# Layer-1 output biases moved from a Pool pre-add on the residual into the PE projection accumulation groups, with shorter PE warm-up runs

A Trainium2 kernel in raw Bass, reviewed for correctness before it was run.

## The reference

~~~python
import numpy as np
import jax
import jax.numpy as jnp
def _softmax(x, axis=-1):
    return jax.nn.softmax(x, axis=axis)
def _gelu(x):
    return jax.nn.gelu(x, approximate=True)
def _silu(x):
    return jax.nn.silu(x)
def _sigmoid(x):
    return jax.nn.sigmoid(x)
def _layernorm(x, axis=-1, eps=1e-05):
    m = jnp.mean(x, axis=axis, keepdims=True)
    v = jnp.var(x, axis=axis, keepdims=True)
    return (x - m) / jnp.sqrt(v + eps)
def _scatter_add(tgt, idx, src, axis=0):
    return tgt.at[idx].add(src)
def _segment_sum(src, seg, n):
    return jax.ops.segment_sum(src, seg, n)
kernel_name = 'mk_seq_preln_d1_jaxref_r8_a54337'
def setup_inputs(seed: int=0):
    np.random.seed(seed)
    _w = jnp.asarray
    def _L0_attn_setup():
        import jax, jax.numpy as jnp
        import numpy as np
        DEPTH = 2
        DIM = 128
        SDIM = 32
        B = 32
        S = 64
        EPS = 1e-05
        def _run_selective_scan(x, Wd, bd, Wi, bi, A_log, Wo, bo):
            delta = jax.nn.softplus(jnp.einsum('bsd,dn->bsn', x, Wd) + bd)
            u = jnp.einsum('bsd,dn->bsn', x, Wi) + bi
            decay = jnp.exp(-delta * jax.nn.softplus(A_log))
            drive = delta * u
            def step(h, t):
                d, g = t
                h = d * h + g
                return (h, h)
            h0 = jnp.zeros((x.shape[0], Wd.shape[1]), x.dtype)
            final, hs = jax.lax.scan(step, h0, (decay.swapaxes(0, 1), drive.swapaxes(0, 1)))
            hs = hs.swapaxes(0, 1)
            y = jnp.einsum('bsn,nd->bsd', hs, Wo) + bo
            return (y, final)
        def _reference_tuple_inner(shot_embeddings, Wd, bd, Wi, bi, A_log, Wo, bo, Ws, bs, gamma, beta):
            hidden = shot_embeddings
            class_state = None
            for l in range(Wd.shape[0]):
                hidden, state = _run_selective_scan(hidden, Wd[l], bd[l], Wi[l], bi[l], A_log[l], Wo[l], bo[l])
                class_state = jnp.einsum('bn,nd->bd', state, Ws[l]) + bs[l]
                hidden = hidden + class_state[:, None, :]
            pooled = class_state + hidden.mean(axis=1)
            mu = pooled.mean(axis=-1, keepdims=True)
            var = pooled.var(axis=-1, keepdims=True)
            class_repr = (pooled - mu) / jnp.sqrt(var + EPS) * gamma + beta
            return (class_repr, hidden)
        key = jax.random.key(seed)
        ks = jax.random.split(key, 10)
        sc = 0.02
        return {'shot_embeddings': jax.random.normal(ks[0], (B, S, DIM), jnp.float32), 'Wd': jax.random.normal(ks[1], (DEPTH, DIM, SDIM), jnp.float32) * sc, 'bd': jnp.zeros((DEPTH, SDIM), jnp.float32), 'Wi': jax.random.normal(ks[2], (DEPTH, DIM, SDIM), jnp.float32) * sc, 'bi': jnp.zeros((DEPTH, SDIM), jnp.float32), 'A_log': jax.random.normal(ks[3], (DEPTH, SDIM), jnp.float32), 'Wo': jax.random.normal(ks[4], (DEPTH, SDIM, DIM), jnp.float32) * sc, 'bo': jnp.zeros((DEPTH, DIM), jnp.float32), 'Ws': jax.random.normal(ks[5], (DEPTH, SDIM, DIM), jnp.float32) * sc, 'bs': jnp.zeros((DEPTH, DIM), jnp.float32), 'gamma': jnp.ones((DIM,), jnp.float32), 'beta': jnp.zeros((DIM,), jnp.float32)}
    _L0_attn_in = _L0_attn_setup()
    def _L0_ffn_setup():
        import jax, jax.numpy as jnp
        import numpy as np
        B, S, D, O, E, K = (2, 256, 128, 128, 8, 2)
        key = jax.random.key(seed)
        ks = jax.random.split(key, 6)
        def w(k, shape, fan_in):
            return jax.random.normal(k, shape, jnp.float32) * fan_in ** (-0.5)
        return {'x': jax.random.normal(ks[0], (B, S, D), jnp.float32), 'gate_w': w(ks[1], (E, D), D), 'gate_b': jnp.zeros((E,), jnp.float32), 'w1': w(ks[2], (E, D, O), D), 'b1': jnp.zeros((E, O), jnp.float32), 'w2': w(ks[3], (E, O, O), O), 'b2': jnp.zeros((E, O), jnp.float32), 'w3': w(ks[4], (E, O, O), O), 'b3': jnp.zeros((E, O), jnp.float32)}
    _L0_ffn_in = _L0_ffn_setup()
    _d = {'L0_attn_shot_embeddings': _L0_attn_in['shot_embeddings'], 'L0_attn_Wd': _L0_attn_in['Wd'], 'L0_attn_bd': _L0_attn_in['bd'], 'L0_attn_Wi': _L0_attn_in['Wi'], 'L0_attn_bi': _L0_attn_in['bi'], 'L0_attn_A_log': _L0_attn_in['A_log'], 'L0_attn_Wo': _L0_attn_in['Wo'], 'L0_attn_bo': _L0_attn_in['bo'], 'L0_attn_Ws': _L0_attn_in['Ws'], 'L0_attn_bs': _L0_attn_in['bs'], 'L0_attn_gamma': _L0_attn_in['gamma'], 'L0_attn_beta': _L0_attn_in['beta'], 'L0_ffn_gate_w': _L0_ffn_in['gate_w'], 'L0_ffn_gate_b': _L0_ffn_in['gate_b'], 'L0_ffn_w1': _L0_ffn_in['w1'], 'L0_ffn_b1': _L0_ffn_in['b1'], 'L0_ffn_w2': _L0_ffn_in['w2'], 'L0_ffn_b2': _L0_ffn_in['b2'], 'L0_ffn_w3': _L0_ffn_in['w3'], 'L0_ffn_b3': _L0_ffn_in['b3']}
    _x0 = _d['L0_attn_shot_embeddings']
    _d['L0_attn_shot_embeddings'] = jax.random.normal(jax.random.fold_in(jax.random.key(seed), 1), (4, 512, 128), dtype=_x0.dtype)
    del _x0
    return _d
def reference(L0_attn_shot_embeddings, L0_attn_Wd, L0_attn_bd, L0_attn_Wi, L0_attn_bi, L0_attn_A_log, L0_attn_Wo, L0_attn_bo, L0_attn_Ws, L0_attn_bs, L0_attn_gamma, L0_attn_beta, L0_ffn_gate_w, L0_ffn_gate_b, L0_ffn_w1, L0_ffn_b1, L0_ffn_w2, L0_ffn_b2, L0_ffn_w3, L0_ffn_b3):
    def _L0_attn_ref(shot_embeddings, Wd, bd, Wi, bi, A_log, Wo, bo, Ws, bs, gamma, beta):
        import jax, jax.numpy as jnp
        import numpy as np
        DEPTH = 2
        DIM = 128
        SDIM = 32
        B = 32
        S = 64
        EPS = 1e-05
        def _run_selective_scan(x, Wd, bd, Wi, bi, A_log, Wo, bo):
            delta = jax.nn.softplus(jnp.einsum('bsd,dn->bsn', x, Wd) + bd)
            u = jnp.einsum('bsd,dn->bsn', x, Wi) + bi
            decay = jnp.exp(-delta * jax.nn.softplus(A_log))
            drive = delta * u
            def step(h, t):
                d, g = t
                h = d * h + g
                return (h, h)
            h0 = jnp.zeros((x.shape[0], Wd.shape[1]), x.dtype)
            final, hs = jax.lax.scan(step, h0, (decay.swapaxes(0, 1), drive.swapaxes(0, 1)))
            hs = hs.swapaxes(0, 1)
            y = jnp.einsum('bsn,nd->bsd', hs, Wo) + bo
            return (y, final)
        def _reference_tuple_inner(shot_embeddings, Wd, bd, Wi, bi, A_log, Wo, bo, Ws, bs, gamma, beta):
            hidden = shot_embeddings
            class_state = None
            for l in range(Wd.shape[0]):
                hidden, state = _run_selective_scan(hidden, Wd[l], bd[l], Wi[l], bi[l], A_log[l], Wo[l], bo[l])
                class_state = jnp.einsum('bn,nd->bd', state, Ws[l]) + bs[l]
                hidden = hidden + class_state[:, None, :]
            pooled = class_state + hidden.mean(axis=1)
            mu = pooled.mean(axis=-1, keepdims=True)
            var = pooled.var(axis=-1, keepdims=True)
            class_repr = (pooled - mu) / jnp.sqrt(var + EPS) * gamma + beta
            return (class_repr, hidden)
        return _reference_tuple_inner(shot_embeddings, Wd, bd, Wi, bi, A_log, Wo, bo, Ws, bs, gamma, beta)[1]
    def _L0_ffn_ref(x, gate_w, gate_b, w1, b1, w2, b2, w3, b3):
        import jax, jax.numpy as jnp
        import numpy as np
        B, S, D, O, E, K = (2, 256, 128, 128, 8, 2)
        probs = jax.nn.softmax(x @ gate_w.T + gate_b, axis=-1)
        _, topi = jax.lax.top_k(probs, K)
        onehot = jax.nn.one_hot(topi, E, dtype=probs.dtype)
        cw = jnp.einsum('bske,bsk->bse', onehot, probs[..., :K])
        out = jnp.zeros(x.shape[:2] + (O,), x.dtype)
        for e in range(E):
            h = jax.nn.relu(x @ w1[e] + b1[e])
            h = jax.nn.relu(h @ w2[e] + b2[e])
            h = h @ w3[e] + b3[e]
            out = out + cw[..., e:e + 1] * h
        return out
    x = L0_attn_shot_embeddings
    x = x + _L0_attn_ref(_layernorm(x, axis=-1), L0_attn_Wd, L0_attn_bd, L0_attn_Wi, L0_attn_bi, L0_attn_A_log, L0_attn_Wo, L0_attn_bo, L0_attn_Ws, L0_attn_bs, L0_attn_gamma, L0_attn_beta)
    x = x + _L0_ffn_ref(_layernorm(x, axis=-1), L0_ffn_gate_w, L0_ffn_gate_b, L0_ffn_w1, L0_ffn_b1, L0_ffn_w2, L0_ffn_b2, L0_ffn_w3, L0_ffn_b3)
    return x
_drawn_inputs = setup_inputs
def setup_inputs(seed=0):
    import zlib
    import numpy as np
    out = dict(_drawn_inputs(seed))
    spreads = {'L0_attn_bd': (0.0, 2.0),
     'L0_attn_bi': (0.0, 0.1),
     'L0_attn_bo': (0.0, 0.1),
     'L0_attn_bs': (0.0, 0.1),
     'L0_attn_gamma': (1.0, 0.2),
     'L0_attn_beta': (0.0, 0.1),
     'L0_ffn_gate_b': (0.0, 0.1),
     'L0_ffn_b1': (0.0, 0.744),
     'L0_ffn_b2': (0.0, 0.517),
     'L0_ffn_b3': (0.0, 0.353)}
    factors = {'L0_attn_Wd': 30.323}
    for name, (base, spread) in spreads.items():
        noise = np.random.default_rng([zlib.crc32(name.encode()), seed]).standard_normal(out[name].shape)
        drawn = base * np.exp(spread * noise) if base else spread * noise
        out[name] = jnp.asarray(drawn.astype(out[name].dtype))
    for name, factor in factors.items():
        out[name] = (out[name] * factor).astype(out[name].dtype)
    return out
~~~

## The kernel before

This version passed the check below.

Parts that the change does not touch are left out, as marked.

~~~python
from contextlib import ExitStack
import concourse.bass as bass
from concourse import mybir
F32 = mybir.dt.float32
F16 = mybir.dt.float16
ALU = mybir.AluOpType
ACT = mybir.ActivationFunctionType
AX = mybir.AxisListType
P = 128
B, S, D = 4, 512, 128
N = 32
L = 2
E = 8
J = S // P
ITEMS = J * E
EPS = 1e-5
WARM = (9, 8)
AHEAD = 2
LAG2, LAG3 = 2, 4
DEPTH = 4
NORM_ACT, NORM_POOL, NORM_VECTOR = ((0,), (0, 1)), ((3,), (2, 3)), (1, 2)
GROUPS = ((0, 1), (1, J))
POOL_L2 = [(0, 2, 4, 5, 6, 7), (0, 1, 2, 4, 6), (0, 2, 4, 6)]
GSTEPS = 18
CAP = 20.0
FAR = -1e30
R_BO, R_BS, R_BD, R_BI, R_A = 0, L, 2 * L, 3 * L, 4 * L
ROWS_SCAN = 5 * L
R_B1, R_B2, R_GW = ROWS_SCAN, ROWS_SCAN + E, ROWS_SCAN + 2 * E
ROWS_FFN = 3 * E
ROWS = ROWS_SCAN + ROWS_FFN
def program(nc, x_in, Wd, bd, Wi, bi, A_log, Wo, bo, Ws, bs, gate_w, gate_b, w1, b1, w2, b2, w3, b3, out):
    with ExitStack() as ctx:
        def sb(name, shape, dt=F32):
            return ctx.enter_context(nc.sbuf_tensor(name, shape, dt))
        def sem(name):
            return ctx.enter_context(nc.semaphore(name))
        bank = [ctx.enter_context(nc.psum_tensor(f"bank{i}", [P, 512], F32)) for i in range(8)]
        ZD, ZI = bank[0], bank[1]
        Z2H = [bank[0:2], [bank[7], bank[2]]]
        XT = bank[2:6]
        RB = bank[2]
        PROJ = [*bank[3:6], bank[2]]
        IDLE = bank[5]
        MISC = bank[6]
        WCEN, COMP = bank[7], bank[7]
        TR2 = [bank[7], bank[6], bank[6], bank[7]]
        GATE, CWT, B3P = bank[7], bank[7], [bank[6], bank[6], bank[7], bank[6]]
        Z1, Z2, Y = bank[0:2], bank[3:5], [bank[5], bank[2]]
        ident = sb("ident", [P, P])
        centre = sb("centre", [P, P])
        of_batch = sb("of_batch", [P, B])
        of_tile = sb("of_tile", [B * E, B])
        eps = sb("eps", [P, 1])
        first = sb("first", [P, E])
        rows = sb("rows", [ROWS_SCAN, P])
        rows_ffn = sb("rows_ffn", [ROWS_FFN, P])
        cols = sb("cols", [P, ROWS])
        wdi = sb("wdi", [P, L, 2, N])
        wcen = sb("wcen", [P, 2, N])
        wos0 = sb("wos0", [2 * N, D])
        wosT = sb("wosT", [P, 2, B, N])
        wdi1 = sb("wdi1", [P, 2, B, N])
        bobs = sb("bobs", [P, 2, D])
        bsum1 = sb("bsum1", [P, D])
        bsum0 = sb("bsum0", [P, 1])
        comp = sb("comp", [P, 2, 2, P])
        wos1 = sb("wos1", [P, 2, D])
        wo1 = sb("wo1", [P, B, D])
        ws1 = sb("ws1", [P, B, D])
        const2 = sb("const2", [P, 2])
        bias2 = sb("bias2", [P, 2])
        spa = sb("spa", [P, 4, L])
        nspa = sb("nspa", [P, L])
        gw16 = sb("gw16", [P, 2, E], F16)
        gb = sb("gb", [P, E])
        b3r = sb("b3r", [B * E, D])
        b3d = sb("b3d", [B * E, B, D])
        b3h = sb("b3h", [B * E, B, D], F16)
        b3l = sb("b3l", [B * E, B, D], F16)
        xt = sb("xt", [P, J, B, D])
        stats = sb("stats", [P, B, J, 6])
        var = sb("var", [P, 4, B, J])
        lnv1 = sb("lnv1", [P, B, J])
        rstd1 = sb("rstd1", [P, B, J])
        rexp = sb("rexp", [P, J, B, N])
        rb = sb("rb", [P, S])
        xT = sb("xT", [P, B, S])
        stats2 = sb("stats2", [P, J, B, 6])
        mv = sb("mv", [P, J, B, 2])
        lnv = sb("lnv", [P, J, B])
        rstd = sb("rstd", [P, J, B])
        nmr = sb("nmr", [P, J, B])
# ... lines 94 to 101 left out
        drive = sb("drive", [P, S])
        hs = sb("hs", [P, L, S])
        last = sb("last", [P, P])
        wf = sb("wf", [P, 3, E, D])
# ... lines 106 to 115 left out
        T = J * B
        lg = sb("lg", [P, T, E])
        dl = sb("dl", [P, T, E])
        m1 = sb("m1", [P, T])
        m2 = sb("m2", [P, T])
        eq = sb("eq", [P, T, E])
        sc = sb("sc", [P, T, E])
        ms = sb("ms", [P, T])
        top1 = sb("top1", [P, T, E])
        top2 = sb("top2", [P, T, E])
        ex = sb("ex", [P, T, E])
        den = sb("den", [P, T])
        pr = sb("pr", [P, T, 2])
        cw = sb("cw", [P, T, E])
        cwTh = sb("cwTh", [B * E, J, P], F16)
        cwTl = sb("cwTl", [B * E, J, P], F16)
        x_here = [sem(f"x_here{b}") for b in range(B)]
        w_here = [sem(f"w_here{i}") for i in range(3)]
        rows_here, ffn_rows_here, wdi_here, wos_here, bobs_here, wos1_here, gb_here, b3_here = (
            sem(n) for n in ("rows_here", "ffn_rows_here", "wdi_here", "wos_here", "bobs_here", "wos1_here", "gb_here", "b3_here"))
        ident_done, constants_done, centre_done, masks_done, blocks_done = (
            sem(n) for n in ("ident_done", "constants_done", "centre_done", "masks_done", "blocks_done"))
        rowsT_mm, ffn_rowsT_mm, cols_done, ffn_cols_done, wcen_mm, wcen_done, wosT_mm, wosT_done, comp_mm, comp_done = (
            sem(n) for n in ("rowsT_mm", "ffn_rowsT_mm", "cols_done", "ffn_cols_done", "wcen_mm", "wcen_done", "wosT_mm", "wosT_done", "comp_mm", "comp_done"))
        xT_mm, xT_done, var_done, lnv1_done, rstd1_done, rexp_done, rb_mm, rb_done = (
            sem(n) for n in ("xT_mm", "xT_done", "var_done", "lnv1_done", "rstd1_done", "rexp_done", "rb_mm", "rb_done"))
        a_low, a_act, a_done = sem("a_low"), sem("a_act"), sem("a_done")
        zd_mm, zi_mm, zd_done, zi_done, z_low, z_exp, z_log, z_delta, z_decay, z_drive, scanned = (
            sem(n) for n in ("zd_mm", "zi_mm", "zd_done", "zi_done", "z_low", "z_exp", "z_log", "z_delta", "z_decay",
                             "z_drive", "scanned"))
        bsum_done, const_done, bias_mm, bias_done = (sem(n) for n in ("bsum_done", "const_done", "bias_mm", "bias_done"))
        biased, last_done, proj_mm = sem("biased"), sem("last_done"), sem("proj_mm")
        ln_stat, ln_log, ln_rstd, ln_nmr, norm_act, norm_pool, norm_vector, ln_tr, ln_hi, ln_lo = (
            sem(n) for n in ("ln_stat", "ln_log", "ln_rstd", "ln_nmr", "norm_act", "norm_pool", "norm_vector", "ln_tr", "ln_hi", "ln_lo"))
        gate_mm, gate_step, gate_exp, cwT_mm, cwT_done, b3_mm, b3_added = (
            sem(n) for n in ("gate_mm", "gate_step", "gate_exp", "cwT_mm", "cwT_done", "b3_mm", "b3_added"))
        wh_done, wl_done = sem("wh_done"), sem("wl_done")
        dve = sem("dve")
        z1_mm, z2_mm, y_mm = sem("z1_mm"), sem("z2_mm"), sem("y_mm")
        r1_done, h1_done, l1_done, r2_done, h2_done = (
            sem(n) for n in ("r1_done", "h1_done", "l1_done", "r2_done", "h2_done"))
        l2_pool, l2_dve, y_used = sem("l2_pool"), sem("l2_dve"), sem("y_used")
        b3_split, half_done, stored = sem("b3_split"), sem("half_done"), sem("stored")
        block = ctx.enter_context(nc.Block())
        def at(item, plus=1):
            c, k = item
            return c * E + (k + plus)
        def back(c, k, lag):
            return (c, k - lag) if k >= lag else (c - 1, k - lag + E)
        def real(item):
            c, k = item
            return not isinstance(c, int) or 0 <= c * E + k < ITEMS
        def wait(eng, s, value):
            if not isinstance(value, int) or value > 0:
                eng.wait_ge(s, value)
        def l2_on_pool(c):
            return POOL_L2[c] if isinstance(c, int) and c < AHEAD else POOL_L2[AHEAD]
        def wait_l2(eng, item, plus=1):
            c, k = item[0], item[1] + plus - 1
            if k < 0:
# ... lines 176 to 195 left out
        HALVES = [slice(0, S // 2), slice(S // 2, S)]
        def by_batch(psum):
            return psum[:, :].rearrange("p (b d) -> p b d", b=B)
        @block.sync
        def _(sp):
            for b in range(B):
                sp.dma_start(xt[:, :, b, :], x_in[b].rearrange("(j p) d -> p j d", p=P)).then_inc(x_here[b], 16)
            for r, v in ((R_BD, bd), (R_BI, bi), (R_A, A_log)):
                sp.dma_start(rows[r:r + L, :].rearrange("l (b n) -> l b n", b=B),
                             v.unsqueeze(1).to_broadcast([L, B, N])).then_inc(rows_here, 16)
            for r, v in ((R_BO, bo), (R_BS, bs)):
                sp.dma_start(rows[r:r + L, :], v).then_inc(rows_here, 16)
            for i, w in enumerate((w1, w2, w3)):
                sp.dma_start(wf[:, i, :, :], w.rearrange("e d o -> d e o")).then_inc(w_here[i], 16)
            for c in range(J - 1):
                sp.wait_ge(y_used, (c + 1) * E)
                sp.dma_start(out[:, c * P:(c + 1) * P, :].rearrange("b p d -> p b d"), xt[:, c, :, :]).then_inc(stored, 16)
            for n, (s, value) in enumerate(((half_done, 1), (y_used, ITEMS))):
                sp.wait_ge(s, value)
                half = slice(n * B // 2, (n + 1) * B // 2)
                sp.dma_start(out[half, S - P:S, :].rearrange("b p d -> p b d"), xt[:, J - 1, half, :]).then_inc(stored, 16)
            sp.wait_ge(stored, 16 * (J - 1 + 2))
        @block.gpsimd
        def _(pool):
            pool.memset(ident[:, :], 0.0).then_inc(ident_done, 1)
            pool.wait_ge(ident_done, 1)
            pool.affine_select(out=ident[:, :], in_=ident[:, :], compare_op=ALU.not_equal, fill=1.0, base=0,
                               pattern=[[-1, P]], channel_multiplier=1).then_inc(ident_done, 1)
            for w, v in enumerate((Wo, Ws)):
                pool.dma_start(wos1[:, w, :], v[1].partition_broadcast(B)).then_inc(wos1_here, 16)
            for i, v in enumerate((bo, bs)):
                pool.dma_start(bobs[:, i, :], v[1].partition_broadcast(P)).then_inc(bobs_here, 16)
            for r, v in ((R_B1, b1), (R_B2, b2), (R_GW, gate_w)):
                pool.dma_start(rows_ffn[r - ROWS_SCAN:r - ROWS_SCAN + E, :], v).then_inc(ffn_rows_here, 16)
            pool.dma_start(b3r[:, :], b3.partition_broadcast(B)).then_inc(b3_here, 16)
            pool.dma_start(gb[:, :], gate_b.partition_broadcast(P)).then_inc(gb_here, 16)
            pool.wait_ge(masks_done, 2)
            pool.wait_ge(wos1_here, 32)
            for w, to in enumerate((wo1, ws1)):
                pool.tensor_tensor(to[:, :, :], wos1[:, w, :].unsqueeze(1).to_broadcast([P, B, D]),
                                   of_batch[:, :].unsqueeze(2).to_broadcast([P, B, D]), ALU.mult).then_inc(blocks_done, 1)
            pool.wait_ge(b3_here, 16)
            pool.wait_ge(blocks_done, 2)
            pool.tensor_tensor(b3d[:, :, :], b3r[:, :].unsqueeze(1).to_broadcast([B * E, B, D]),
                               of_tile[:, :].unsqueeze(2).to_broadcast([B * E, B, D]), ALU.mult).then_inc(blocks_done, 1)
            pool.wait_ge(bobs_here, 32)
            pool.tensor_tensor(bsum1[:, :], bobs[:, 0, :], bobs[:, 1, :], ALU.add).then_inc(biased, 1)
            pool.wait_ge(biased, 1)
            pool.wait_ge(xT_mm, B)
            pool.wait_ge(var_done, 1)
            for j in range(J):
                pool.tensor_tensor(xt[:, j, :, :], xt[:, j, :, :], bsum1[:, :].unsqueeze(1).to_broadcast([P, B, D]), ALU.add).then_inc(biased, 1)
            def low_weights(i):
                pool.wait_ge(wh_done, i + 1)
                pool.tensor_tensor(wl[:, i, :, :], wf[:, i, :, :], wh[:, i, :, :], ALU.subtract).then_inc(wl_done, 1)
            low_weights(0)
            low_weights(1)
            def normalise(j):
                pool.wait_ge(ln_nmr, j + 1)
                if j >= 2:
                    pool.wait_ge(ln_tr, j - 1)
                for t in NORM_POOL[min(j, 1)]:
                    done = pool.tensor_scalar(xn[:, j % 2, t, :], xt[:, j, t, :], rstd[:, j, t:t + 1], nmr[:, j, t:t + 1],
                                              ALU.mult, ALU.add)
                done.then_inc(norm_pool, 1)
            normalise(0)
            low_weights(2)
            normalise(1)
            def step(c, k):
                item = (c, k)
                if place(c, k) == 5:
                    normalise(3)
                if real(item):
                    pool.wait_ge(r1_done, at(item))
                    pool.wait_ge(h1_done, at(item))
                    wait(pool, z2_mm, at(item, 1 - DEPTH))
                    pool.tensor_tensor(l1[:, k % DEPTH, :], r1[:, k % DEPTH, :], h1[:, k % DEPTH, :], ALU.subtract).then_inc(l1_done, 1)
                if place(c, k) == 3:
                    normalise(2)
                item = back(c, k, LAG2)
# ... lines 276 to 282 left out
        def _(act):
# ... lines 284 to 288 left out
            for b in range(B):
                act.wait_ge(xT_mm, b + 1)
                act.activation(xT[:, b, :], XT[b][:, :], ACT.Copy).then_inc(xT_done, 1)
            act.wait_ge(var_done, 4)
            act.activation(lnv1[:, :, :], var[:, 3, :, :], ACT.Ln, bias=eps[:, :], scale=1.0 / D).then_inc(lnv1_done, 1)
            act.wait_ge(lnv1_done, 1)
# ... lines 295 to 334 left out
            def normalise(j):
# ... lines 336 to 338 left out
                for t in NORM_ACT[min(j, 1)]:
                    done = act.activation(xn[:, j % 2, t, :], xt[:, j, t, :], ACT.Identity, bias=nmr[:, j, t:t + 1],
                                          scale=rstd[:, j, t:t + 1])
                done.then_inc(norm_act, 1)
# ... lines 343 to 353 left out
            meanwhile = {0: [(normalise, 1)], 1: [(gate_exps, 0)], 2: [(high, 1), (rstd_of, 2)], 3: [(normalise, 2)], 4: [(rstd_of, 3)],
                         5: [(normalise, 3), (high, 2)], 6: [(high, 3)], 9: [(gate_exps, 1)]}
            def step(c, k):
                item = (c, k)
                if real(item):
                    act.wait_ge(z1_mm, at(item))
                    wait(act, l1_done, at(item, 1 - DEPTH))
                    bias = cols[:, R_B1 + k:R_B1 + k + 1]
                    act.activation(r1[:, k % DEPTH, :], Z1[k % 2][:, :], ACT.Relu, bias=bias).then_inc(r1_done, 1)
                    wait(act, z2_mm, at(item, 1 - DEPTH))
                    act.activation(h1[:, k % DEPTH, :], Z1[k % 2][:, :], ACT.Relu, bias=bias).then_inc(h1_done, 1)
                item = back(c, k, LAG2)
                if real(item):
                    e = item[1]
                    act.wait_ge(z2_mm, at(item))
                    wait_l2(act, item, 1 - DEPTH)
                    act.activation(r2[:, e % DEPTH, :], Z2[e % 2][:, :], ACT.Relu, bias=cols[:, R_B2 + e:R_B2 + e + 1]).then_inc(r2_done, 1)
                for work, j in meanwhile.get(place(c, k), []):
                    work(j)
            over_items(act, step, LAG2)
        @block.vector
        def _(v):
            steps = [0]
            def then(done):
                steps[0] += 1
                done.then_inc(dve, 1)
                v.wait_ge(dve, steps[0])
            v.memset(eps[:, :], EPS)
            for e in range(E):
                done = v.memset(first[:, e:e + 1], float(E - e))
            done.then_inc(constants_done, 1)
            v.wait_ge(ident_done, 2)
            v.tensor_scalar(centre[:, :], ident[:, :], -1.0 / D, None, ALU.add).then_inc(centre_done, 1)
            v.tensor_reduce(of_batch[:, :], ident[:, :].rearrange("p (b n) -> p b n", b=B), AX.X, ALU.add).then_inc(masks_done, 1)
            v.tensor_reduce(of_tile[:, :], ident[0:B * E, 0:B * E].rearrange("p (t e) -> p t e", t=B), AX.X, ALU.add).then_inc(masks_done, 1)
            for b in range(B):
                v.wait_ge(x_here[b], 16)
                for j in range(J):
                    done = v.bn_stats(stats[:, b, j, :], xt[:, j, b, :])
                if b == 1:
                    v.wait_ge(wcen_mm, 1)
                    v.tensor_copy(wcen[:, :, :], WCEN[:, 0:2 * N].rearrange("p (w n) -> p w n", w=2)).then_inc(wcen_done, 1)
            then(done)
            v.tensor_tensor(var[:, 0, :, :], stats[:, :, :, 2], stats[:, :, :, 5], ALU.add).then_inc(var_done, 1)
            v.tensor_tensor(var[:, 1, :, :], stats[:, :, :, 1], stats[:, :, :, 4], ALU.subtract).then_inc(var_done, 1)
            v.wait_ge(var_done, 2)
            v.tensor_tensor(var[:, 2, :, :], var[:, 1, :, :], var[:, 1, :, :], ALU.mult).then_inc(var_done, 1)
            v.wait_ge(var_done, 3)
            v.scalar_tensor_tensor(var[:, 3, :, :], var[:, 2, :, :], D / 4.0, var[:, 0, :, :], ALU.mult, ALU.add).then_inc(var_done, 1)
            v.tensor_copy(wdi1[:, :, :, :], wdi[:, 1, :, :].unsqueeze(2).to_broadcast([P, 2, B, N]))
            v.wait_ge(wosT_mm, 1)
            v.tensor_copy(wosT[:, :, :, :], MISC[:, 64:64 + 2 * N].rearrange("p (w n) -> p w n", w=2).unsqueeze(2).to_broadcast([P, 2, B, N])).then_inc(wosT_done, 1)
            v.wait_ge(rstd1_done, 1)
            v.tensor_copy(rexp[:, :, :, :], rstd1[:, :, :].rearrange("p b j -> p j b").unsqueeze(3).to_broadcast([P, J, B, N])).then_inc(rexp_done, 1)
            for l in range(L):
                if l == 0:
                    v.wait_ge(zd_mm, 1)
# ... lines 411 to 420 left out
                for i, h in enumerate(HALVES):
                    if l == 0:
                        v.wait_ge(zd_done, i + 1)
                    else:
                        v.wait_ge(zd_mm, i + 2)
                    v.tensor_scalar(lowz[:, h], zs[i][0], bias_d, CAP, ALU.add, ALU.min).then_inc(z_low, 1)
                if l == 0:
                    v.tensor_scalar(spa[:, 0, :], cols[:, R_A:R_A + L], CAP, None, ALU.min).then_inc(a_low, 1)
                    v.tensor_tensor(bsum0[:, :], cols[:, R_BO:R_BO + 1], cols[:, R_BS:R_BS + 1], ALU.add).then_inc(bsum_done, 1)
                    v.wait_ge(zi_mm, 1)
                    v.tensor_tensor(zi[:, :], ZI[:, :], rb[:, :], ALU.mult).then_inc(zi_done, 1)
# ... lines 432 to 434 left out
                    v.wait_ge(comp_mm, 2)
                    v.tensor_tensor(const2[:, :], MISC[:, 128:130], cols[:, R_BD + 1:R_BI + 2:L], ALU.add).then_inc(const_done, 1)
                    v.wait_ge(zi_done, 1)
                def scan(i):
# ... lines 439 to 441 left out
                    if i == 1:
                        v.wait_ge(scanned, n - 1)
                    v.tensor_tensor_scan(hs[:, l, h], decay[:, h], drive[:, h],
                                         0.0 if i == 0 else hs[:, l, h.start - 1:h.start], ALU.mult, ALU.add).then_inc(scanned, 1)
                for i, h in enumerate(HALVES):
                    v.wait_ge(z_log, 2 * l + i + 1)
                    v.scalar_tensor_tensor(delta[:, h], zs[i][0], bias_d, logz[:, h], ALU.add, ALU.max).then_inc(z_delta, 1)
                    if i == 1:
                        scan(0)
                    if l == 0:
                        v.wait_ge(zi_done, 1)
                    else:
                        v.wait_ge(zi_mm, i + 2)
                    v.wait_ge(z_delta, 2 * l + i + 1)
                    v.scalar_tensor_tensor(drive[:, h], zs[i][1], bias_i, delta[:, h], ALU.add, ALU.mult).then_inc(z_drive, 1)
                if l == 1:
                    v.wait_ge(ffn_rowsT_mm, 1)
                    v.tensor_copy(cols[:, ROWS_SCAN:ROWS], MISC[:, 0:ROWS_FFN]).then_inc(ffn_cols_done, 1)
                scan(1)
                if l == 0:
                    v.wait_ge(const_done, 1)
                    v.wait_ge(bias_mm, 2)
                    v.tensor_tensor(bias2[:, :], MISC[:, 132:134], const2[:, :], ALU.add).then_inc(bias_done, 1)
            v.wait_ge(scanned, 2 * L)
            v.tensor_copy(last[:, :], hs[:, 1, S - 1:S].to_broadcast([P, P])).then_inc(last_done, 1)
            v.wait_ge(ffn_cols_done, 1)
            then(v.tensor_copy(gw16[:, 0, :], cols[:, R_GW:R_GW + E]))
            v.tensor_tensor(gw16[:, 1, :], cols[:, R_GW:R_GW + E], gw16[:, 0, :], ALU.subtract)
            v.wait_ge(b3_split, 1)
            v.tensor_tensor(b3l[:, :, :], b3d[:, :, :], b3h[:, :, :], ALU.subtract).then_inc(b3_split, 1)
            def add_proj(j):
                v.wait_ge(biased, j + 2)
                v.wait_ge(proj_mm, j + 1)
                then(v.tensor_tensor(xt[:, j, :, :], xt[:, j, :, :], by_batch(PROJ[j]), ALU.add))
            def low(j):
                v.wait_ge(ln_hi, j + 1)
                v.tensor_tensor(xl[:, j, :], TR2[j][:, :], xh[:, j, :], ALU.subtract).then_inc(ln_lo, 1)
            def weave(big, small):
                small = list(small)
                for work in big:
                    if small:
                        small.pop(0)()
                    work()
                for work in small:
                    work()
            def statistics(j, small=(), between=None):
                def moments(t):
                    done = v.bn_stats(stats2[:, j, t, :], xt[:, j, t, :])
                    if t == B - 1:
                        steps[0] += 1
                        done.then_inc(dve, 1)
                        if between:
                            between()
                        v.wait_ge(dve, steps[0])
                def aggregate(t):
                    done = v.bn_aggr(mv[:, j, t, :], stats2[:, j, t, :])
                    if t == B - 1:
                        done.then_inc(ln_stat, 1)
                weave([lambda t=t, f=f: f(t) for f in (moments, aggregate) for t in range(B)], small)
            def shift(j):
# ... lines 502 to 506 left out
            def gate(h, *which):
# ... lines 508 to 510 left out
                def over_e(t):
                    return t[:, tiles].unsqueeze(2).to_broadcast(wide)
                firsts = first[:, :].unsqueeze(1).to_broadcast(wide)
                for n in which:
                    if n == 0:
                        v.wait_ge(gate_mm, h + 1)
                        done = v.tensor_tensor(lg[:, tiles, :], GATE[:, 0:count * E].rearrange("p (t e) -> p t e", e=E),
                                               gb[:, :].unsqueeze(1).to_broadcast(wide), ALU.add)
                        done.then_inc(gate_step, 1)
                        continue
# ... lines 521 to 531 left out
                    elif n == 6:
                        done = v.scalar_tensor_tensor(lg[:, tiles, :], top1[:, tiles, :], FAR, dl[:, tiles, :], ALU.mult, ALU.add)
                    elif n == 7:
                        done = v.tensor_reduce(m2[:, tiles], lg[:, tiles, :], AX.X, ALU.max)
# ... lines 536 to 541 left out
                    elif n == 12:
                        v.wait_ge(gate_exp, h + 1)
                        done = v.tensor_reduce(den[:, tiles], ex[:, tiles, :], AX.X, ALU.add)
                    elif n == 13:
                        done = v.reciprocal(den[:, tiles], den[:, tiles])
                    elif n == 14:
                        done = v.tensor_tensor(pr[:, tiles, :], ex[:, tiles, 0:2], den[:, tiles].unsqueeze(2).to_broadcast([P, count, 2]), ALU.mult)
                    elif n == 15:
                        done = v.tensor_tensor(top1[:, tiles, :], top1[:, tiles, :], pr[:, tiles, 0:1].to_broadcast(wide), ALU.mult)
                    elif n == 16:
                        done = v.tensor_tensor(top2[:, tiles, :], top2[:, tiles, :], pr[:, tiles, 1:2].to_broadcast(wide), ALU.mult)
                    else:
                        done = v.tensor_tensor(cw[:, tiles, :], top1[:, tiles, :], top2[:, tiles, :], ALU.add)
                    done.then_inc(gate_step, 1)
            v.wait_ge(constants_done, 1)
# ... lines 557 to 560 left out
            for t in NORM_VECTOR:
                done = v.tensor_scalar(xn[:, 0, t, :], xt[:, 0, t, :], rstd[:, 0, t:t + 1], nmr[:, 0, t:t + 1], ALU.mult, ALU.add)
            done.then_inc(norm_vector, 1)
            add_proj(1)
# ... lines 565 to 576 left out
            def add_b3(j):
                v.wait_ge(b3_mm, j + 1)
                if j < 2:
                    v.wait_ge(y_used, (6, 10)[j])
                v.tensor_tensor(xt[:, j, :, :], xt[:, j, :, :], by_batch(B3P[j]), ALU.add).then_inc(b3_added, 1)
            def before_sums(i):
                if i == 0:
# ... lines 584 to 596 left out
            def step(c, k):
# ... lines 598 to 607 left out
                if real(item):
# ... lines 609 to 615 left out
                    def weigh(t):
                        y = xt[:, chunk, t, :]
                        done = v.scalar_tensor_tensor(y, Y[e % 2][:, t * D:(t + 1) * D], cw[:, chunk * B + t, e:e + 1], y, ALU.mult, ALU.add)
                        if t == B - 1:
                            done.then_inc(y_used, 1)
# ... lines 621 to 631 left out
        def _(pe):
            def keep_warm(n):
                for _ in range(n):
                    pe.matmul(IDLE[:, 0:P], ident[:, :], ident[:, :], start=True, stop=True)
            pe.wait_ge(ident_done, 2)
            for b in range(B):
                pe.wait_ge(x_here[b], 16)
                for j in range(J):
                    done = pe.transpose(XT[b][:, j * P:(j + 1) * P], xt[:, j, b, :], ident[:, :])
                done.then_inc(xT_mm, 1)
                if b == 0:
                    pe.wait_ge(wdi_here, 32)
                    pe.wait_ge(centre_done, 1)
                    pe.matmul(WCEN[:, 0:2 * N], centre[:, :], wdi[:, 0, :, :], start=True, stop=True).then_inc(wcen_mm, 1)
            pe.wait_ge(wos_here, 32)
            pe.transpose(MISC[:, 64:64 + 2 * N], wos0[:, :], ident[0:2 * N, 0:2 * N]).then_inc(wosT_mm, 1)
            pe.wait_ge(wcen_done, 1)
            pe.wait_ge(xT_done, B)
            for kind, z, z_mm in ((0, ZD, zd_mm), (1, ZI, zi_mm)):
                for b in range(B):
                    done = pe.matmul(z[b * N:(b + 1) * N, :], wcen[:, kind, :], xT[:, b, :], start=True, stop=True)
                done.then_inc(z_mm, 1)
                if kind == 0:
                    pe.wait_ge(rexp_done, 1)
                    for j in range(J):
                        done = pe.transpose(RB[:, j * P:(j + 1) * P], rexp[:, j, :, :], ident[:, :])
                    done.then_inc(rb_mm, 1)
                    pe.wait_ge(wosT_done, 1)
                    pe.wait_ge(rows_here, 16 * 5)
                    pe.transpose(MISC[:, 0:ROWS_SCAN], rows[:, :], ident[0:ROWS_SCAN, 0:ROWS_SCAN]).then_inc(rowsT_mm, 1)
                    for w in range(2):
                        done = pe.matmul(COMP[:, w * 2 * P:(w + 1) * 2 * P], wosT[:, w, :, :], wdi1[:, :, :, :], start=True, stop=True)
                    done.then_inc(comp_mm, 1)
            pe.wait_ge(cols_done, 1)
            pe.wait_ge(bsum_done, 1)
            for kind in range(2):
                done = pe.matmul(MISC[:, 128 + kind:129 + kind], wdi1[:, kind, :, :], bsum0[:, :], start=True, stop=True)
            done.then_inc(comp_mm, 1)
            keep_warm(WARM[0])
            pe.wait_ge(zi_done, 1)
            pe.wait_ge(comp_done, 1)
            pe.wait_ge(const_done, 1)
            def inputs(i, kind, z_mm):
                pe.matmul(Z2H[i][kind][:, HALVES[i]], comp[:, 0, kind, :], hs[:, 0, HALVES[i]], start=True, stop=True).then_inc(z_mm, 1)
            pe.wait_ge(scanned, 1)
            inputs(0, 0, zd_mm)
            pe.wait_ge(scanned, 2)
            for kind in range(2):
                pe.matmul(MISC[:, 132 + kind:133 + kind], comp[:, 1, kind, :], hs[:, 0, S - 1:S], start=True, stop=True).then_inc(bias_mm, 1)
            inputs(1, 0, zd_mm)
            inputs(0, 1, zi_mm)
            inputs(1, 1, zi_mm)
            pe.wait_ge(ffn_rows_here, 16 * 3)
            pe.wait_ge(bias_done, 1)
            pe.transpose(MISC[:, 0:ROWS_FFN], rows_ffn[:, :], ident[0:ROWS_FFN, 0:ROWS_FFN]).then_inc(ffn_rowsT_mm, 1)
            keep_warm(WARM[1])
            pe.wait_ge(blocks_done, 2)
            pe.wait_ge(scanned, 3)
            def proj_hidden(j):
                if j == J // 2:
                    pe.wait_ge(scanned, 4)
                pe.matmul(PROJ[j][:, :], hs[:, 1, j * P:(j + 1) * P], wo1[:, :, :], start=True, stop=False)
            def proj_class(j):
                if j == 0:
                    pe.wait_ge(last_done, 1)
                pe.matmul(PROJ[j][:, :], last[:, :], ws1[:, :, :], start=False, stop=True).then_inc(proj_mm, 1)
            for j in range(J - 1):
                proj_hidden(j)
                proj_class(j)
            def transposes(j):
                pe.wait_ge(norm_act, j + 1)
                pe.wait_ge(norm_pool, j + 1)
                if j == 0:
                    pe.wait_ge(norm_vector, 1)
                if j == 2:
                    pe.wait_ge(ln_lo, 2)
                if j == 3:
                    pe.wait_ge(cwT_done, 1)
                for t in range(B):
                    done = pe.transpose(TR2[j][:, t * P:(t + 1) * P], xn[:, j % 2, t, :], ident[:, :])
                done.then_inc(ln_tr, 1)
            def gates(h):
                pe.wait_ge(ln_lo, GROUPS[h][1])
                if h == 1:
                    pe.wait_ge(gate_step, 1)
                    pe.wait_ge(cwT_done, 1)
                for n in range(B * (GROUPS[h][1] - GROUPS[h][0])):
                    j, to, tok = GROUPS[h][0] + n // B, GATE[:, n * E:(n + 1) * E], slice(n % B * P, (n % B + 1) * P)
                    pe.matmul(to, xh[:, j, tok], gw16[:, 0, :], start=True, stop=False)
                    pe.matmul(to, xl[:, j, tok], gw16[:, 0, :], start=False, stop=False)
                    done = pe.matmul(to, xh[:, j, tok], gw16[:, 1, :], start=False, stop=True)
                done.then_inc(gate_mm, 1)
            def weights_transposed(h):
# ... lines 725 to 744 left out
            def step(c, k):
                item = (c, k)
                i = place(c, k)
                if real(item):
# ... lines 749 to 754 left out
                    z = Z1[k % 2][:, :]
                    pe.matmul(z, wh[:, 0, k, :], xh[:, c, :], start=True, stop=False)
                    pe.matmul(z, wl[:, 0, k, :], xh[:, c, :], start=False, stop=False)
                    if k == 0:
                        pe.wait_ge(ln_lo, layernormed)
                    pe.matmul(z, wh[:, 0, k, :], xl[:, c, :], start=False, stop=True).then_inc(z1_mm, 1)
                if i == 0:
                    gates(0)
                item = back(c, k, LAG2)
                if real(item):
# ... lines 765 to 771 left out
                    z = Z2[e % 2][:, :]
                    pe.matmul(z, wh[:, 1, e, :], h1[:, q, :], start=True, stop=False)
                    pe.matmul(z, wl[:, 1, e, :], h1[:, q, :], start=False, stop=False)
                    pe.wait_ge(l1_done, at(item))
                    pe.matmul(z, wh[:, 1, e, :], l1[:, q, :], start=False, stop=True).then_inc(z2_mm, 1)
                item = back(c, k, LAG3)
                if real(item):
# ... lines 779 to 785 left out
                    for n, (h, w) in enumerate(((h2, wh), (h2, wl), (l2, wh))):
                        if n == 2:
                            wait_l2(pe, item)
                        for t in range(B):
                            done = pe.matmul(Y[e % 2][:, t * D:(t + 1) * D], h[:, q, t * P:(t + 1) * P], w[:, 2, e, :],
                                             start=(n, t) == (0, 0), stop=(n, t) == (2, B - 1), skip_group_check=True)
                    done.then_inc(y_mm, 1)
                for work, j in meanwhile.get(i, []):
                    work(j)
            over_items(pe, step, LAG3)
_INS = ["L0_attn_shot_embeddings", "L0_attn_Wd", "L0_attn_bd", "L0_attn_Wi", "L0_attn_bi", "L0_attn_A_log", "L0_attn_Wo",
        "L0_attn_bo", "L0_attn_Ws", "L0_attn_bs", "L0_ffn_gate_w", "L0_ffn_gate_b", "L0_ffn_w1", "L0_ffn_b1", "L0_ffn_w2",
        "L0_ffn_b2", "L0_ffn_w3", "L0_ffn_b3"]
def kernel(**inputs):
    import numpy as _np
    import concourse.bacc as _bacc
    from concourse.bass_utils import run_bass_kernel_spmd as _run
    nc = _bacc.Bacc("TRN2", target_bir_lowering=False, num_devices=1)
    arrays, args = {}, []
    for name in _INS:
        a = _np.ascontiguousarray(inputs[name])
        arrays[f"in_{name}"] = a
        args.append(nc.dram_tensor(f"in_{name}", a.shape, mybir.dt.from_np(a.dtype), kind="ExternalInput").ap())
    args.append(nc.dram_tensor("result", [B, S, D], F32, kind="ExternalOutput").ap())
# ... lines 810 to 813 left out
~~~

## The change

The second scan layer's `bo` and `bs` used to be broadcast to 128 partitions, summed on Pool and added to every tile of `xt` before the projection was added. The new version loads them as two rows and lets the PE add them: a K=2 matmul of `ones2` against `bobs` opens each `PROJ` accumulation group, and the hidden and class matmuls accumulate on top. This takes five large elementwise operations off Pool and a wait off Vector. The bias matmuls fill PE time that dummy warm-up matmuls held, so `WARM` shrinks.

~~~diff
--- before.py
+++ after.py
@@ -13,9 +13,9 @@
 E = 8
 J = S // P
 ITEMS = J * E
 EPS = 1e-5
-WARM = (9, 8)
+WARM = (4, 4)
 AHEAD = 2
 LAG2, LAG3 = 2, 4
 DEPTH = 4
 NORM_ACT, NORM_POOL, NORM_VECTOR = ((0,), (0, 1)), ((3,), (2, 3)), (1, 2)
@@ -60,10 +60,10 @@
         wcen = sb("wcen", [P, 2, N])
         wos0 = sb("wos0", [2 * N, D])
         wosT = sb("wosT", [P, 2, B, N])
         wdi1 = sb("wdi1", [P, 2, B, N])
-        bobs = sb("bobs", [P, 2, D])
-        bsum1 = sb("bsum1", [P, D])
+        bobs = sb("bobs", [2, D])
+        ones2 = sb("ones2", [2, P])
         bsum0 = sb("bsum0", [P, 1])
         comp = sb("comp", [P, 2, 2, P])
         wos1 = sb("wos1", [P, 2, D])
         wo1 = sb("wo1", [P, B, D])
@@ -143,9 +143,9 @@
         zd_mm, zi_mm, zd_done, zi_done, z_low, z_exp, z_log, z_delta, z_decay, z_drive, scanned = (
             sem(n) for n in ("zd_mm", "zi_mm", "zd_done", "zi_done", "z_low", "z_exp", "z_log", "z_delta", "z_decay",
                              "z_drive", "scanned"))
         bsum_done, const_done, bias_mm, bias_done = (sem(n) for n in ("bsum_done", "const_done", "bias_mm", "bias_done"))
-        biased, last_done, proj_mm = sem("biased"), sem("last_done"), sem("proj_mm")
+        ones_done, last_done, proj_mm = sem("ones_done"), sem("last_done"), sem("proj_mm")
         ln_stat, ln_log, ln_rstd, ln_nmr, norm_act, norm_pool, norm_vector, ln_tr, ln_hi, ln_lo = (
             sem(n) for n in ("ln_stat", "ln_log", "ln_rstd", "ln_nmr", "norm_act", "norm_pool", "norm_vector", "ln_tr", "ln_hi", "ln_lo"))
         gate_mm, gate_step, gate_exp, cwT_mm, cwT_done, b3_mm, b3_added = (
             sem(n) for n in ("gate_mm", "gate_step", "gate_exp", "cwT_mm", "cwT_done", "b3_mm", "b3_added"))
@@ -223,9 +223,9 @@
                                pattern=[[-1, P]], channel_multiplier=1).then_inc(ident_done, 1)
             for w, v in enumerate((Wo, Ws)):
                 pool.dma_start(wos1[:, w, :], v[1].partition_broadcast(B)).then_inc(wos1_here, 16)
             for i, v in enumerate((bo, bs)):
-                pool.dma_start(bobs[:, i, :], v[1].partition_broadcast(P)).then_inc(bobs_here, 16)
+                pool.dma_start(bobs[i:i + 1, :], v[1:2, :]).then_inc(bobs_here, 16)
             for r, v in ((R_B1, b1), (R_B2, b2), (R_GW, gate_w)):
                 pool.dma_start(rows_ffn[r - ROWS_SCAN:r - ROWS_SCAN + E, :], v).then_inc(ffn_rows_here, 16)
             pool.dma_start(b3r[:, :], b3.partition_broadcast(B)).then_inc(b3_here, 16)
             pool.dma_start(gb[:, :], gate_b.partition_broadcast(P)).then_inc(gb_here, 16)
@@ -237,15 +237,8 @@
             pool.wait_ge(b3_here, 16)
             pool.wait_ge(blocks_done, 2)
             pool.tensor_tensor(b3d[:, :, :], b3r[:, :].unsqueeze(1).to_broadcast([B * E, B, D]),
                                of_tile[:, :].unsqueeze(2).to_broadcast([B * E, B, D]), ALU.mult).then_inc(blocks_done, 1)
-            pool.wait_ge(bobs_here, 32)
-            pool.tensor_tensor(bsum1[:, :], bobs[:, 0, :], bobs[:, 1, :], ALU.add).then_inc(biased, 1)
-            pool.wait_ge(biased, 1)
-            pool.wait_ge(xT_mm, B)
-            pool.wait_ge(var_done, 1)
-            for j in range(J):
-                pool.tensor_tensor(xt[:, j, :, :], xt[:, j, :, :], bsum1[:, :].unsqueeze(1).to_broadcast([P, B, D]), ALU.add).then_inc(biased, 1)
             def low_weights(i):
                 pool.wait_ge(wh_done, i + 1)
                 pool.tensor_tensor(wl[:, i, :, :], wf[:, i, :, :], wh[:, i, :, :], ALU.subtract).then_inc(wl_done, 1)
             low_weights(0)
@@ -378,8 +371,9 @@
                 steps[0] += 1
                 done.then_inc(dve, 1)
                 v.wait_ge(dve, steps[0])
             v.memset(eps[:, :], EPS)
+            v.memset(ones2[:, :], 1.0).then_inc(ones_done, 1)
             for e in range(E):
                 done = v.memset(first[:, e:e + 1], float(E - e))
             done.then_inc(constants_done, 1)
             v.wait_ge(ident_done, 2)
@@ -469,9 +463,8 @@
             v.tensor_tensor(gw16[:, 1, :], cols[:, R_GW:R_GW + E], gw16[:, 0, :], ALU.subtract)
             v.wait_ge(b3_split, 1)
             v.tensor_tensor(b3l[:, :, :], b3d[:, :, :], b3h[:, :, :], ALU.subtract).then_inc(b3_split, 1)
             def add_proj(j):
-                v.wait_ge(biased, j + 2)
                 v.wait_ge(proj_mm, j + 1)
                 then(v.tensor_tensor(xt[:, j, :, :], xt[:, j, :, :], by_batch(PROJ[j]), ALU.add))
             def low(j):
                 v.wait_ge(ln_hi, j + 1)
@@ -666,8 +659,14 @@
             pe.wait_ge(bsum_done, 1)
             for kind in range(2):
                 done = pe.matmul(MISC[:, 128 + kind:129 + kind], wdi1[:, kind, :, :], bsum0[:, :], start=True, stop=True)
             done.then_inc(comp_mm, 1)
+            def proj_bias(j):
+                pe.matmul(PROJ[j][:, :], ones2[:, :], bobs[:, :].unsqueeze(1).to_broadcast([2, B, D]), start=True, stop=False)
+            pe.wait_ge(bobs_here, 32)
+            pe.wait_ge(ones_done, 1)
+            proj_bias(0)
+            proj_bias(1)
             keep_warm(WARM[0])
             pe.wait_ge(zi_done, 1)
             pe.wait_ge(comp_done, 1)
             pe.wait_ge(const_done, 1)
@@ -684,14 +683,17 @@
             pe.wait_ge(ffn_rows_here, 16 * 3)
             pe.wait_ge(bias_done, 1)
             pe.transpose(MISC[:, 0:ROWS_FFN], rows_ffn[:, :], ident[0:ROWS_FFN, 0:ROWS_FFN]).then_inc(ffn_rowsT_mm, 1)
             keep_warm(WARM[1])
+            proj_bias(2)
             pe.wait_ge(blocks_done, 2)
             pe.wait_ge(scanned, 3)
             def proj_hidden(j):
                 if j == J // 2:
                     pe.wait_ge(scanned, 4)
-                pe.matmul(PROJ[j][:, :], hs[:, 1, j * P:(j + 1) * P], wo1[:, :, :], start=True, stop=False)
+                if j == J - 1:
+                    proj_bias(j)
+                pe.matmul(PROJ[j][:, :], hs[:, 1, j * P:(j + 1) * P], wo1[:, :, :], start=False, stop=False)
             def proj_class(j):
                 if j == 0:
                     pe.wait_ge(last_done, 1)
                 pe.matmul(PROJ[j][:, :], last[:, :], ws1[:, :, :], start=False, stop=True).then_inc(proj_mm, 1)
~~~

## The check

The check is the build for the chip, then a run in the instruction-level simulator with its race detector on. The run must end, and the outputs must be finite and agree with the reference within bounds. The ways it can end:

A. it passes
B. a data race: two accesses to the same memory (SBUF, PSUM or DRAM) that nothing orders, a PSUM bank conflict among them
C. a semaphore race: a wait that different increments can meet, or an increment or clear that is not ordered with a wait and can change what the wait sees
D. deadlock or hang: instructions wait on each other for ever, whether the build finds the cycle, the simulator stops, or the run times out
E. NaN or inf turns up in an output or on the way
F. wrong values: finite, but they differ from the reference by more than the check allows
G. a read of memory that was never written or still holds another tile's data, or an access out of bounds
H. the build refuses the kernel: no space, an operand or instruction that the hardware rules do not allow, or a check of the builder such as low-precision accumulation
I. the chip stops the program with an error

## The review, before the run

**PSUM banks held open.** This is the riskiest part, because the groups now open much earlier. `PROJ` is banks 3, 4, 5, 2.
- `proj_bias(0)` and `proj_bias(1)` open banks 3 and 4 before `keep_warm(WARM[0])`. Their earlier contents are `XT[1]` and `XT[2]`, read by ACT, and the PE has already passed `pe.wait_ge(xT_done, B)`.
- Until `proj_hidden(0)`, the PE writes only `Z2H` (banks 0, 1, 7, 2), MISC (bank 6) and bank 5 (IDLE and `PROJ[2]`). Nothing clears the bits or overwrites data in banks 3 and 4.
- Bank 5 is also IDLE, and `keep_warm` writes it with `start=True`. `proj_bias(2)` comes after `keep_warm(WARM[1])`, the last warm-up, so its bias survives.
- Bank 2 is `Z2H[1][1]`, which Vector reads for the second-half `drive` of layer 1. `proj_bias(3)` sits inside `proj_hidden(3)`, after `proj_hidden(2)` passed `pe.wait_ge(scanned, 4)`. The fourth scan follows that read on Vector, so the bank is free.

**Accumulation flags.** The bias matmul has `start=True` over the full bank and all 128 output partitions. Hidden is now `start=False, stop=False`, and class is `start=False, stop=True`. All three write the same 512 columns. The Trainium skill's PSUM page says a matmul without the first flag adds where the bit is set, and the bias matmul sets every bit. Open groups in different banks do not disturb each other.

**Removed ordering on `xt`.** Pool no longer writes `xt`, so dropping the `biased` wait from `add_proj` loses no producer.
- Vector's write must still follow the PE transposes that read `xt`. The chain is `xT_mm` to ACT, `xT_done` back to PE, then `proj_mm`, on which `add_proj` waits with `j + 1`.
- Vector's own `bn_stats` reads are closed by `then(done)`.
- Pool and ACT read `xt` in `normalise` after `ln_nmr`, downstream of `add_proj` and its statistics.

**Pool running earlier.** `low_weights` still waits for `wh_done`, and `normalise` for `ln_nmr` and `ln_tr`. The dropped `xT_mm` and `var_done` waits guarded only the removed adds. `wl` has its own buffer.

**New operands.**
- `ones2` is fully written by a Vector memset, and PE waits `ones_done` for 1.
- Each `bobs` row is filled by one DMA from `v[1:2, :]`, [1,128] on both sides. PE waits `bobs_here` for 32, the full total of two DMAs at 16.
- All later bias matmuls follow those waits in PE order.

**Deadlock.** The `bobs` DMAs issue after only `ident_done`, and the memset is near Vector's start. Neither depends on PE's later work.

**Shapes.** `lhsT` is [2,128] and `rhs` is [2,4,128] with a zero step in the middle, giving 512 columns, one bank. Passing a 3-D `rhs` to a 2-D output already happens with `wo1[:, :, :]`. Small contraction is already used by the 10-row `rows` transpose.

**Numerics.** Ones times the two rows gives `bo[1] + bs[1]` on every token and batch block, in fp32. The reference adds exactly that once. Layer 0's biases still go through `bsum0`, and the first layernorm's statistics and transposes used unbiased `xt` in both versions.

**Least trusted place.** The zero-step moving operand `bobs[:, :].unsqueeze(1).to_broadcast([2, B, D])` is new on the PE; the visible code materialises its broadcast stationary operands. Dim 0 still steps one row and the later dims are plain element steps, which fits the operand form on the skill's SBUF page. A smaller doubt is a leftover use of `biased` or `bsum1` in unseen lines; every visible use is gone.

Chances: A 0.92, B 0.02, C 0.005, D 0.01, E 0.005, F 0.015, G 0.005, H 0.015, I 0.005.

Forecast: A

## The result

The version passed the check. It also gave the right result on a Trainium2 chip.

## Why

The change rests on four PSUM accumulation groups whose opening matmul is new, three of them opened earlier than before. `PROJ = [*bank[3:6], bank[2]]` puts them in banks 3, 4, 5 and 2, and each bank also has other users.

**Banks 3 and 4.** `proj_bias(0)` and `proj_bias(1)` open these before `keep_warm(WARM[0])`. They held `XT[1]` and `XT[2]`, which ACT copies out. The PE passed `pe.wait_ge(xT_done, B)` earlier in its own stream, so the reads are over. From there to `proj_hidden(0)` the PE writes only the `Z2H` banks 0, 1, 7 and 2, MISC in bank 6 and bank 5, as IDLE and as `PROJ[2]`. Nothing touches banks 3 and 4 while their groups stand open.

**Bank 5.** `IDLE = bank[5]` is also `PROJ[2]`. `proj_bias(2)` stands after `keep_warm(WARM[1])`, the last warm-up before the projection. Suppose it had stood beside `proj_bias(1)`. Each warm-up matmul is `start=True`, so on a chip it would have cleared the written-bits of the whole bank and put the identity product into columns 0 to 127. On a chip, the `start=False` hidden matmul would then have added onto that identity, and overwritten the bias in columns 128 to 511. That ordering was not run.

**Bank 2.** `PROJ[3]` shares this bank with `Z2H[1][1]`, which carries layer 1's second-half input projection. `proj_bias(3)` is called only inside `proj_hidden` under `if j == J - 1:`. The loop `for j in range(J - 1)` has by then run `proj_hidden(2)`, which waits `pe.wait_ge(scanned, 4)`. On Vector the fourth scan comes after the `drive` operation that takes the last operand from that projection. Opened next to `proj_bias(2)`, the group would have preceded even `pe.wait_ge(scanned, 3)`, and nothing would have ordered it with Vector's read. That was not run either.

**Flags.** The hidden matmul changed from `start=True` to `start=False` together with the new opener. Bias, hidden and class all cover the same 512 columns and 128 partitions, so every element is first overwritten by the bias and then added to twice. Left at `start=True`, the hidden matmul would on a chip have discarded `bo[1] + bs[1]`. The inputs draw both with spread 0.1, so these terms are not zero.

**New operands.** `ones2` is written whole by one memset, and the PE waits `pe.wait_ge(ones_done, 1)`. Each of the two `bobs` rows comes from one DMA, and `pe.wait_ge(bobs_here, 32)` is their full total. These waits precede `proj_bias(0)`, and all later bias matmuls follow in PE order.

**Removed waits.** Pool no longer writes `xt`, so `biased` had no producer left to protect against. Vector's write in `add_proj` must still follow the PE transposes that read `xt`. It waits `v.wait_ge(proj_mm, j + 1)`, and the PE raises `proj_mm` after its own wait on `xT_done`. Vector itself waited `x_here[b]` and closed its `bn_stats` reads with `then(done)`.

**Numbers.** A contraction over two rows of ones gives `bo[1] + bs[1]` for each token and batch block, once, as the reference does. The biases are now summed with the projection before meeting `xt`, so rounding differs slightly from the earlier order. The result stayed within bounds.

The evidence does not settle whether the change saves time, since no timing is shown. The call of `proj_hidden(3)` and the binding of `zs` to the `Z2H` banks for layer 1 lie in lines left out, and no run with one ordering removed is shown.

## On a chip

For this version the question is closed as far as one chip run goes, since the result was right on a Trainium2 chip. The Trainium skill's PSUM page says that written-bits persist from earlier kernels, and that one group clearing another's bits gives wrong numbers with no error. By the code, each `PROJ` group opens with a full-bank `start=True` matmul, so it does not depend on inherited bits.

## The review in hindsight

The forecast was right. The deciding step was listing every PE write between `proj_bias(0)` and `proj_hidden(0)` by bank number, with two conclusions: "`proj_bias(2)` comes after `keep_warm(WARM[1])`, the last warm-up, so its bias survives" and, for bank 2, that the fourth `scanned` follows Vector's read. Those two placements are where the rewrite could most easily have failed.

The check on removed waits was also sound. It replaced `biased` by a concrete chain through `xT_done` and `proj_mm` instead of assuming that a deleted producer frees everything.

The zero-step moving operand `bobs[:, :].unsqueeze(1).to_broadcast([2, B, D])`, named as least trusted, built and ran correctly. One small gap is that the numerics paragraph did not say that the order of the additions changed; here that cost nothing the check could see.

## What to carry to other kernels

When a matmul is added in front of an accumulation group, list every write to that bank between the new opener and the old one, warm-up matmuls included, because one `start=True` clears the written-bits of the whole bank in the quadrants it writes. Check that the former opener lost its `start=True` and, where the matmuls are meant to add onto the same elements as here, that they all cover the same columns and partitions. Check also that the bank's last reader is ordered before the new, earlier write. When a producer and its semaphore are removed, look for the accesses that its wait ordered by the way, and name the chain that still orders them.
